# A change to a kernel

A Trainium2 kernel in raw Bass for eight cores. Each change is traced through the code before it is run; then its result is given, and at the end why.

## The inputs

From the reference program:

~~~python
kernel_name = 'mk_xattn_seq_d2_seqx_r4_d8e294'
~~~

The reference program's inputs, by name, type and shape, before any split over the cores:

~~~text
x: float32 [8, 256, 512]
ctx_2048: float32 [8, 256, 512]
L0_xattn_Wq: float32 [32, 256]
L0_xattn_bq: float32 [32]
L0_xattn_Wk: float32 [32, 256]
L0_xattn_bk: float32 [32]
L0_xattn_Wv: float32 [256, 256]
L0_xattn_bv: float32 [256]
L1_xattn_ln1_w: float32 [512]
L1_xattn_ln1_b: float32 [512]
L1_xattn_ln2_w: float32 [512]
L1_xattn_ln2_b: float32 [512]
L1_xattn_maa_x: float32 [512]
L1_xattn_maa_w1: float32 [512, 160]
L1_xattn_maa_w2: float32 [5, 32, 512]
L1_xattn_maa_stack: float32 [1, 5, 512]
L1_xattn_time_decay: float32 [512]
L1_xattn_td_w1: float32 [512, 64]
L1_xattn_td_w2: float32 [64, 512]
L1_xattn_u: float32 [32, 16, 1]
L1_xattn_Wr: float32 [512, 512]
L1_xattn_Wk: float32 [512, 512]
L1_xattn_Wv: float32 [512, 512]
L1_xattn_Wg: float32 [512, 512]
L1_xattn_Wo: float32 [512, 512]
L1_xattn_gn_w: float32 [512]
L1_xattn_gn_b: float32 [512]
L1_xattn_ffn_maa_k: float32 [512]
L1_xattn_ffn_maa_r: float32 [512]
L1_xattn_Wfk: float32 [512, 512]
L1_xattn_Wfr: float32 [512, 512]
L1_xattn_Wfv: float32 [512, 512]
~~~

## The kernel

This version passes the check below. Parts that the changes do not touch are left out, as marked.

~~~python
from contextlib import ExitStack
import concourse.bass as bass
from concourse import mybir
ALU = mybir.AluOpType
ACT = mybir.ActivationFunctionType
AX_X = mybir.AxisListType.X
F32 = mybir.dt.float32
NCORES = 8
P = 128
TOK, E = 256, 512
NH = 2
T = TOK // NH
NT = E // P
DQ = 32
H, D = 32, 16
SL = E // P
G = D // SL
DM, DD = 32, 64
NMIX = 5
MIX_K, MIX_W, MIX_V, MIX_R, MIX_G = range(NMIX)
ROW = TOK + 1
HROW = T + 1
HT = T // 2
# ... lines 24 to 29 left out
NCH = SL * G // GP
# ... lines 31 to 34 left out
VECS = ["ln1_w", "ln1_b", "maa_x", "time_decay", "u", "gn_w", "gn_b", "ln2_w", "ln2_b", "ffn_k", "ffn_r"]
IDENT0 = 0
BV0 = IDENT0 + P
VEC0 = BV0 + NH
MAA0 = VEC0 + len(VECS) * SL
CONST_W = MAA0 + NMIX * SL
HEADS_W = H + 2 * P
# ... lines 42 to 49 stand in the diff
_INS = ["wqk", "bqk", "ctx", "x", "wv", "consts", "heads", "state", "maa_w1", "maa_w2", "td_w1", "td_w2",
        "Wv", "Wk", "Wr", "Wg", "Wo", "Wfk", "Wfr", "Wfv"]
def xattn_rwkv_kernel(nc, io, out_dram):
    with ExitStack() as ctx:
        def sb(name, *shape):
            return ctx.enter_context(nc.sbuf_tensor(name, list(shape), F32))
        def sem(name):
            return ctx.enter_context(nc.semaphore(name))
# ... lines 58 to 70 left out
        w_proj = {n: sb(n, P, SL, SL, P) for n in ["Wr", "Wk", "Wv", "Wg", "Wfk"]}
# ... lines 72 to 74 left out
        vecs = {n: consts[:, VEC0 + i * SL:VEC0 + (i + 1) * SL] for i, n in enumerate(VECS)}
# ... lines 76 to 100 left out
        k_sb, v_sb, gate = (sb(n, P, SL, TOK) for n in ["k_sb", "v_sb", "gate"])
        w_tok1, k_mod = (x[:, :, :].rearrange("p a (c t) -> p (a c) t", t=TOK) for x in (x_in, ctx_in))
        pair_decay = sb("pair_decay", P, NH, SL, T1)
        bonus, bonus_v2 = exp_T[:, 0:2, :].rearrange("p a n -> p (a n)")[:, 0:SL * (T + HT)].rearrange("p (s t) -> p s t", t=T + HT), exp_sum[:, 0:SL * HT].rearrange("p (s t) -> p s t", t=HT)
# ... lines 105 to 116 left out
        xc, sx2 = xa, sx
        xk2, xr2 = ctx_in[:, :, :].rearrange("p a (c t) -> p (a c) t", t=TOK), x_in[:, :, :].rearrange("p a (c t) -> p (a c) t", t=TOK)
        shift_diff = sb("shift_diff", P, T)
        ffn_vecs, ffn_first = sb("ffn_vecs", P, 2, SL), sb("ffn_first", P, 3, SL)
# ... lines 121 to 127 left out
        shift_bank = wo_bank
# ... lines 129 to 131 left out
        def slots(ps):
            return ps[:, :].rearrange("p (s t) -> p s t", t=T)
        def toks(h):
            return slice(h * T, (h + 1) * T)
# ... lines 136 to 143 left out
        x_landed = [sem(f"x{c}_landed") for c in range(NH)]
        w_landed = {n: sem(f"{n}_landed") for n in ["Wv", "Wk", "Wr", "Wg", "Wo", "Wfk", "Wfr", "Wfv"]}
        spread_ready = sem("spread_ready")
        vrep_landed = [sem(f"vrep{gp}_landed") for gp in range(G // GP)]
        out_stored = sem("out_stored")
        consts_set = sem("consts_set")
        q_filled, k_filled, q_ready, k_ready_a, v0_filled, vT_ready = sem("q_filled"), sem("k_filled"), sem("q_ready"), sem("k_ready_a"), sem("v0_filled"), sem("vT_ready")
        scores_filled, max_ready, exp_ready, sum_inv_ready = sem("scores_filled"), sem("max_ready"), sem("exp_ready"), sem("sum_inv_ready")
        attn_ready, attnT_filled = sem("attn_ready"), sem("attnT_filled")
        attnT_ready = [sem(f"attnT{n}_ready") for n in range(NT)]
        attn_filled, x_mid_ready = sem("attn_filled"), sem("x_mid_ready")
        front_filled = sem("front_filled")
        stat_ready, mv_ready, lvar_ready, lrstd_ready, xn_ready = (sem(n) for n in ["stat_ready", "mv_ready", "lvar_ready", "lrstd_ready", "xn_ready"])
        xa_prev_ready = sem("xa_prev_ready")
        xa_ready, sx_ready, sx1_ready, sx1_scaled, xx1_ready = (sem(n) for n in ["xa_ready", "sx_ready", "sx1_ready", "sx1_scaled", "xx1_ready"])
        xx_ready, ha_ready, hb_ready = sem("xx_ready"), sem("ha_ready"), [sem(f"hb{h}_ready") for h in range(NH)]
        mixed = [sem(f"mixed{f}") for f in range(NMIX)]
        xm_ready = [sem(f"xm{f}_ready") for f in range(NMIX)]
        slot_mixed, xv_ready = sem("slot_mixed"), sem("xv_ready")
        tw_ready, rate_ready, decay_ready, first_decay_ready = sem("tw_ready"), sem("rate_ready"), sem("decay_ready"), sem("first_decay_ready")
        w_ready, pair_decay_ready, pair_decay0_ready = sem("w_ready"), sem("pair_decay_ready"), sem("pair_decay0_ready")
        k_ready, v_ready, k_second_ready = sem("k_ready"), sem("v_ready"), sem("k_second_ready")
        k_first0_ready, k_first_ready = sem("k_first0_ready"), sem("k_first_ready")
        gate_ready, gate_w_ready = sem("gate_ready"), sem("gate_w_ready")
        pool_kv_ready, added, pool_added = sem("pool_kv_ready"), sem("added"), sem("pool_added")
# ... lines 169 to 179 stand in the diff
        stat2_ready, mv2_ready, lvar2_ready, lrstd2_ready, xn2_ready = (sem(n) for n in [
            "stat2_ready", "mv2_ready", "lvar2_ready", "lrstd2_ready", "xn2_ready"])
        fk1_filled = sem("fk1_filled")
        xcT_filled, xc_ready, sx2_ready, xk2_ready, xr2_ready = (sem(n) for n in ["xcT_filled", "xc_ready", "sx2_ready", "xk2_ready", "xr2_ready"])
        relu_ready, kk_ready, fr_filled, th_ffn_ready, fv_filled, gated_ffn, out_ready = (sem(n) for n in [
            "relu_ready", "kk_ready", "fr_filled", "th_ffn_ready", "fv_filled", "gated_ffn", "out_ready"])
        DRAINED = {"xnT": (xa_ready, SL), "w1": (ha_ready, 1), "w1b": (hb_ready[0], 1), "k0": (k_second_ready, 1), "r": (prod_ready, NCH),
                   "td1": (tw_ready, 1), "td2": (rate_ready, SL), "g": (gate_ready, 1), "fk": (relu_ready, 1)}
        DRAINED.update({f"m{f}": (xm_ready[f], 1) for f in range(NMIX)})
        DRAINED.update({f"spread{g}": (spread_ready, g + 1) for g in range(G)})
        KEYS_READY = (2, 3)
        def drained(h, use):
            if use == "k":
                return k_second_ready, KEYS_READY[h]
# ... lines 194 to 197 left out
            if use == "m2":
                return (xm_ready[MIX_V], 1) if h > 0 else (slot_mixed, SL)
            if use == "w1" and h > 0:
# ... lines 201 to 203 left out
        def front_bank(h, use):
            return bank[FRONT_BANKS[h, use]]
        def filled(h, use):
            return AT[h, use] + 1
# ... lines 208 to 259 left out
        def _(pe):
# ... lines 261 to 341 left out
            def mix(h, *group):
                if MIX_G in group:
                    pe.wait_ge(hb_ready[h], 1)
                else:
                    pe.wait_ge(ha_ready, h + 1)
                if h > 0:
                    pe.wait_ge(hb_ready[1], 1)
                ps = [slots(claim(h, f"m{f}")) for f in group]
                for s in range(SL):
                    for f, of in zip(group, ps):
                        lo = f * DM % P
                        w2, hid = (maa_w2a, h_a) if f * DM < P else (maa_w2b, h_b)
                        last = mm(of[:, s, :], w2[lo:lo + DM, s, :], hid[lo:lo + DM, toks(h)], start=True, stop=True)
                        if s == SL - 1:
                            last.then_inc(front_filled, 1)
# ... lines 357 to 365 left out
            def project(h, use, name, f, outs=range(SL), last_part=True):
                pe.wait_ge(w_landed[name], 16)
                pe.wait_ge(xm_ready[f], h + 1 if f != MIX_V else 1)
                ps = slots(claim(h, use))
                for o in outs:
                    for s in range(SL):
                        last = mm(ps[:, o, :], w_proj[name][:, s, o, :], xm[f][:, s, :], start=(s == 0), stop=(s == SL - 1))
                if last_part:
                    last.then_inc(front_filled, 1)
            def spread(g):
                pe.wait_ge(v_ready, SL)
                ps = claim(0, f"spread{g}")
                for to in range(G):
                    last = mm(ps[H * to:H * (to + 1), :], ident[:, H * g:H * (g + 1)], v_sb[:, :, toks(0)], start=True, stop=True)
                last.then_inc(front_filled, 1)
            def td_hidden(h):
                pe.wait_ge(xm_ready[MIX_W], h + 1)
                ps = claim(h, "td1")
                for s in range(SL):
                    last = mm(ps[0:DD, 0:T], td_w1[:, s, :], xm[MIX_W][:, s, :], start=(s == 0), stop=(s == SL - 1))
                last.then_inc(front_filled, 1)
            def td_out(h):
                pe.wait_ge(tw_ready, h + 1)
                ps = slots(claim(h, "td2"))
                for s in range(SL):
                    last = mm(ps[:, s, :], td_w2[:, s, :], tw[:, toks(h)], start=True, stop=True)
                last.then_inc(front_filled, 1)
            def wkv_bonus(h):
                pe.wait_ge(w_heads, 16)
                pe.wait_ge(v_ready, SL + 1)
                pe.wait_ge(bonus_cross_ready, h + 1)
                for s in range(SL):
                    last = mm(head_bank[:, 0:T + HT], head_sum, bonus[:, s, :], start=(s == 0), stop=(s == SL - 1))
                last.then_inc(bonus_filled, 1)
            def wkv_reduce(h, s):
                pe.wait_ge(w_heads, 16)
                if s == 0:
# ... lines 403 to 409 stand in the diff
                    rows = states[:, buf(h, s * G // GP + g // GP), (g % GP) * SL:(g % GP + 1) * SL, :]
                    last = mm(reduce_bank[H * g:H * (g + 1), :], red, rows, start=(s == 0), stop=(s == SL - 1))
                last.then_inc(reduced, 1)
            def wkv_bonus_out(h):
                pe.wait_ge(bonus_v_ready, 2 * (h + 1))
                mm(reduce_bank[:, :], ident, bonus_v[:, :, toks(h)], start=False, stop=False)
                mm(seconds(slots(reduce_bank)), ident, bonus_v2[:, :, :], start=False, stop=False)
            def head_means(h, src, ready, ps, done):
                for s in range(SL):
                    pe.wait_ge(ready, h * SL + s // PAIR * PAIR + PAIR)
                    last = mm(ps, head_mean, src[:, s, toks(h)], start=(s == 0), stop=(s == SL - 1))
                last.then_inc(done, 1)
            def token_sum(ps, x, w, slots_of, first, last, cols=slice(0, E)):
# ... lines 423 to 425 left out
            def back_residual(h):
                if h > 0:
                    pe.wait_ge(xr2_ready, h * SL)
# ... lines 429 to 431 left out
            def back_bias(h, slots_of, cols=slice(0, E)):
# ... lines 433 to 435 left out
            def back_wo(h):
                for s in range(SL):
                    pe.wait_ge(normed, SL + s + 1 if h > 0 else SL)
                    last = mm(wo_bank[:, :], yw[:, s, toks(h)], w_tok["Wo"][:, s, :], start=False, stop=(s == SL - 1))
                last.then_inc(wo_filled, 1)
# ... lines 441 to 504 left out
            mix(0, MIX_V, MIX_W, MIX_K, MIX_R)
            fill(FILLS["mix"])
# ... lines 507 to 510 left out
            project(0, "k0", "Wk", MIX_K, range(0, 1))
# ... lines 512 to 515 left out
            project(0, "k", "Wk", MIX_K, range(1, SL))
            front_w1_gate()
            front_w1(1)
            mix(0, MIX_G)
            mix(1, MIX_V, MIX_K)
            project(0, "r", "Wr", MIX_R)
            project(1, "v", "Wv", MIX_V)
            mix(1, MIX_W, MIX_R)
            project(1, "k", "Wk", MIX_K)
            wkv_bonus(0)
            td_hidden(1)
# ... lines 527 to 551 stand in the diff
            back_residual(1)
            head_means(1, y, y_ready, mean_of, mean_filled)
            back_bias(1, range(0, 1))
            back_bias(1, range(1, 2), slice(0, E // 2))
            head_means(1, sq, sq_ready, var_of, var_filled)
            back_bias(1, range(1, 2), slice(E // 2, E))
            back_bias(1, range(2, SL))
            back_wo(1)
# ... lines 560 to 567 left out
        def _(dve):
            v = nc.vector
            def attention():
                dve.wait_ge(w_bqk, 16)
                dve.wait_ge(q_filled, 1)
                v.tensor_scalar(q_rep, q_bank[:, :], bqk[:, 0:1], None, ALU.add).then_inc(q_ready, 1)
# ... lines 574 to 593 left out
            def attention_residual(h):
                dve.wait_ge(w_const, 16)
                dve.wait_ge(attn_filled, h + 1)
                v.scalar_tensor_tensor(x_res[:, h, :], out_bank[h][:, :], bv[:, h:h + 1], x_in[:, h, :], ALU.add, ALU.add).then_inc(x_mid_ready, 1)
            def normalise(dst, h, mean, inv_std, done):
                v.tensor_scalar(dst[:, h, :].rearrange("p (s g h) -> p h g s", s=SL, g=G), x_res[:, h, :].rearrange("p (h g s) -> p h g s", s=SL, g=G),
                                mean, inv_std, ALU.subtract, ALU.mult).then_inc(done, 1)
            def front_ln(h):
# ... lines 602 to 606 left out
                v.tensor_scalar(ln_var[:, h:h + 1], ln_mv[:, h, 1:2], EPS, None, ALU.add).then_inc(lvar_ready, 1)
# ... lines 608 to 610 left out
            def front_tokens(h):
                dve.wait_ge(w_const, 16)
                dve.wait_ge(xa_prev_ready, 1)
                for s in range(SL):
                    now = xa[:, s, h * T + 1:(h + 1) * T + 1]
                    dve.wait_ge(xa_ready, s + 1)
                    v.tensor_tensor(sx[:, s, toks(h)], xa[:, s, h * T:(h + 1) * T], now, ALU.subtract).then_inc(sx_ready, 1)
                    dve.wait_ge(sx_ready, s + 1)
                    v.scalar_tensor_tensor(xx[:, s, :], sx[:, s, toks(h)], vecs["maa_x"][:, s:s + 1], now, ALU.mult, ALU.add).then_inc(xx_ready, 1)
# ... lines 620 to 631 stand in the diff
                x, ps = xm[MIX_V], slots(front_bank(0, "m2"))
                for s in range(SL):
                    v.scalar_tensor_tensor(x[:, s, :], ps[:, s, :], maa_stack[:, MIX_V, s:s + 1], sx[:, s, toks(0)], ALU.add, ALU.mult).then_inc(slot_mixed, 1)
                    dve.wait_ge(slot_mixed, s + 1)
                    v.tensor_tensor(x[:, s, :], x[:, s, :], xa[:, s, 1:T + 1], ALU.add).then_inc(xv_ready, 1)
            def first_decay():
                dve.wait_ge(w_ready, 1)
                v.tensor_tensor(pair_decay[:, 0, 0, 1:T1], firsts(w_tok1[:, 0:1, toks(0)])[:, 0, :], seconds(w_tok1[:, 0:1, toks(0)])[:, 0, :], ALU.mult).then_inc(pair_decay0_ready, 1)
# ... lines 640 to 642 left out
            def first_key():
                dve.wait_ge(w_ready, 1)
                dve.wait_ge(k_ready, 1)
                some = slice(0, 1)
                v.tensor_tensor(firsts(k_mod[:, some, toks(0)]), firsts(k_sb[:, some, toks(0)]), seconds(w_tok1[:, some, toks(0)]), ALU.mult).then_inc(k_first0_ready, 1)
            def decay_of_pairs(h):
                some = slice(1, SL) if h == 0 else slice(0, SL)
                dve.wait_ge(w_ready, 2 + h)
                v.tensor_tensor(pair_decay[:, h, some, 1:T1], firsts(w_tok1[:, some, toks(h)]), seconds(w_tok1[:, some, toks(h)]), ALU.mult).then_inc(pair_decay_ready, 1)
            def wkv_bonus(h):
                dve.wait_ge(k_ready, KEYS_READY[h])
                dve.wait_ge(front_filled, filled(h, "r"))
# ... lines 655 to 662 stand in the diff
                dve.wait_ge(bonus_cross_ready, h + 1)
                dve.wait_ge(w_ready, 2 + h)
                ps = slots(front_bank(h, "r"))
                v.tensor_tensor(seconds(ps), seconds(ps), firsts(w_tok1[:, :, toks(h)]), ALU.mult).then_inc(r_mod_ready, 1)
            def wkv_bonus_v(h):
                dve.wait_ge(bonus_filled, h + 1)
                if h > 0:
                    dve.wait_ge(reduced, SL)
                c_row = head_bank[:, 0:T].unsqueeze(1).to_broadcast([P, SL, T])
                v.tensor_tensor(bonus_v[:, :, toks(h)], v_sb[:, :, toks(h)], c_row, ALU.mult).then_inc(bonus_v_ready, 1)
                c_row = head_bank[:, T:T + HT].unsqueeze(1).to_broadcast([P, SL, HT])
                v.tensor_tensor(bonus_v2[:, :, :], firsts(v_sb[:, :, toks(h)]), c_row, ALU.mult).then_inc(bonus_v_ready, 1)
            def wkv_kv(h, c):
                s, gp = divmod(c, G // GP)
                dve.wait_ge(k_second_ready, 1)
                dve.wait_ge(k_first0_ready, 1)
                dve.wait_ge(spread_ready, GP * (gp + 1))
                v.tensor_tensor(*kv_operands(h, c), ALU.mult).then_inc(kv_ready, 1)
            def wkv_add(h, c):
                dve.wait_ge(kv_ready, c + 1)
                v.tensor_tensor(*add_operands(h, c), ALU.add).then_inc(added, 1)
            def wkv_scan(h, c):
                n = h * SL + c // (G // GP)
# ... lines 686 to 727 left out
            def back_scale(h):
# ... lines 729 to 732 left out
                if h == 0:
                    r_row = rstd_of.unsqueeze(1).to_broadcast([P, SL, T])
                    v.tensor_tensor(slots(reduce_bank), yw[:, :, toks(h)], r_row, ALU.mult).then_inc(scaled, 1)
                    dve.wait_ge(scaled, 1)
                    dve.wait_ge(gate_b_ready, SL)
                    v.tensor_tensor(yw[:, :, toks(h)], slots(reduce_bank), gate_b[:, :, toks(h)], ALU.add).then_inc(normed, SL)
                    return
                for s in range(SL):
                    v.tensor_tensor(yw[:, s, toks(h)], yw[:, s, toks(h)], rstd_of, ALU.mult).then_inc(normed, 1)
            def back_ln(h):
                dve.wait_ge(wo_filled, h + 1)
                v.bn_stats(ln2_stat[:, h, :], wo_bank[:, :]).then_inc(stat2_ready, 1)
                dve.wait_ge(stat2_ready, h + 1)
                v.bn_aggr(ln2_mv[:, h, :], ln2_stat[:, h, :]).then_inc(mv2_ready, 1)
                dve.wait_ge(mv2_ready, h + 1)
                v.tensor_scalar(ln2_var[:, h:h + 1], ln2_mv[:, h, 1:2], EPS, None, ALU.add).then_inc(lvar2_ready, 1)
# ... lines 749 to 751 left out
                normalise(xn2, h, ln2_mv[:, h, 0:1], ln2_rstd[:, h:h + 1], xn2_ready)
            def back_keys(h):
                for s in range(SL):
                    now, n = xc[:, s, h * T + 1:(h + 1) * T + 1], s + 1
                    dve.wait_ge(xc_ready, 1 + h * SL + n)
# ... lines 757 to 770 stand in the diff
                for s in range(SL):
                    v.scalar_tensor_tensor(xr2[:, s, toks(h)], sx2[:, s, toks(h)], vecs["ffn_r"][:, s:s + 1], now[:, s, :], ALU.mult, ALU.add).then_inc(xr2_ready, 1)
            def back_out(h):
                dve.wait_ge(th_ffn_ready, h + 1)
                for c, cols in enumerate(FV_COLS):
                    n = h * len(FV_COLS) + c + 1
                    dve.wait_ge(fv_filled, n)
                    v.scalar_tensor_tensor(th_ffn[:, h, cols], th_ffn[:, h, cols], 1.0, fv_bank[c][:, 0:cols.stop - cols.start], ALU.add, ALU.mult).then_inc(gated_ffn, 1)
                    dve.wait_ge(gated_ffn, n)
                    v.scalar_tensor_tensor(x_res[:, h, cols], th_ffn[:, h, cols], 0.5, x_res[:, h, cols], ALU.mult, ALU.add).then_inc(out_ready, 1)
# ... lines 781 to 793 left out
            mix(0, MIX_W)
            mix(0, MIX_K)
            front_ln_apply(1)
            mix(0, MIX_R)
# ... lines 798 to 806 left out
            mix(1, MIX_V)
            mix(1, MIX_K)
            wkv_bonus(0)
            wkv_receptance(0)
            wkv_scan(0, 2)
            mix(0, MIX_G)
            wkv_scan(0, 3)
            mix(1, MIX_W)
            wkv_prod(0, 0, 2)
            mix(1, MIX_R)
            wkv_bonus_v(0)
            wkv_prod(0, 2, 2)
            wkv_scan(0, 4)
            wkv_scan(0, 5)
            wkv_prod(0, 4, 2)
            decay_of_pairs(1)
# ... lines 823 to 828 stand in the diff
            back_centre(0)
            wkv_scan(1, 1)
# ... lines 831 to 845 stand in the diff
            wkv_scan(1, 7)
            wkv_prod(1, 7)
            back_centre(1)
            back_weight(1)
            back_scale(1)
            back_ln(1)
# ... lines 852 to 857 left out
        def _(act):
# ... lines 859 to 868 left out
            def value_copy(c):
                act.wait_ge(v0_filled, 2 * c + 2)
                a(vT[:, 2 * c:2 * c + 2, :].rearrange("p m c -> p (m c)"), value_bank[c][:, :], ACT.Copy).then_inc(vT_ready, 1)
# ... lines 872 to 877 left out
            def front_xa(h):
                act.wait_ge(front_filled, filled(h, "xnT"))
                ps = slots(front_bank(h, "xnT"))
                for s in range(SL):
                    a(xa[:, s, h * T + 1:(h + 1) * T + 1], ps[:, s, :], ACT.Identity, bias=vecs["ln1_b"][:, s:s + 1], scale=vecs["ln1_w"][:, s:s + 1]).then_inc(xa_ready, 1)
            def front_h(h):
                act.wait_ge(front_filled, filled(h, "w1"))
                ps = front_bank(h, "w1")
# ... lines 886 to 888 left out
            def front_h_gate():
                act.wait_ge(front_filled, filled(0, "w1b"))
                a(h_b[:, toks(0)], front_bank(0, "w1b")[DD:DD + DM, 0:T], ACT.Tanh).then_inc(hb_ready[0], 1)
            def td_hidden(h):
                act.wait_ge(front_filled, filled(h, "td1"))
                a(tw[:, toks(h)], front_bank(h, "td1")[0:DD, 0:T], ACT.Tanh).then_inc(tw_ready, 1)
            def td_rate(h, s):
                act.wait_ge(front_filled, filled(h, "td2"))
                if h > 0:
                    act.wait_ge(w_ready, 2)
                a(rate[:, s, :], slots(front_bank(h, "td2"))[:, s, :], ACT.Exp, bias=vecs["time_decay"][:, s:s + 1]).then_inc(rate_ready, 1)
            def td_token(h, some):
                act.wait_ge(rate_ready, h * SL + some.stop)
                a(w_tok1[:, some, toks(h)], rate[:, some, :], ACT.Exp, scale=-1.0).then_inc(w_ready, 1)
            def td_decay(h, s):
# ... lines 904 to 910 stand in the diff
            def shift_scale():
                act.wait_ge(sx1_ready, 1)
                for s in range(SL):
                    a(xx1[:, s, :], sx[:, s, toks(1)], ACT.Copy, scale=vecs["maa_x"][:, s:s + 1]).then_inc(sx1_scaled, 1)
            def evacuate(h, use, dst, ready):
                act.wait_ge(front_filled, filled(h, use))
                a(dst[:, :, toks(h)], slots(front_bank(h, use)), ACT.Copy).then_inc(ready, 1)
            def spread(g):
                act.wait_ge(front_filled, filled(0, f"spread{g}"))
                a(vrep[:, g, :, toks(0)], slots(front_bank(0, f"spread{g}")), ACT.Copy).then_inc(spread_ready, 1)
            def first_values():
                for o in range(SL):
                    act.wait_ge(front_filled, filled(0, f"v{o}"))
                    a(v_sb[:, o, toks(0)], front_bank(0, f"v{o}")[:, 0:T], ACT.Copy).then_inc(v_ready, 1)
            def keys(h, use, some):
                act.wait_ge(front_filled, filled(h, use))
                ps = slots(front_bank(h, use))[:, some, :]
                a(k_sb[:, some, toks(h)], ps, ACT.Copy).then_inc(k_ready, 1)
                a(seconds(k_mod[:, some, toks(h)]), seconds(ps), ACT.Copy).then_inc(k_second_ready, 1)
            def front_gate(h):
                act.wait_ge(front_filled, filled(h, "g"))
                a(gate[:, :, toks(h)], slots(front_bank(h, "g")), ACT.Silu).then_inc(gate_ready, 1)
            def gate_affine(h):
                act.wait_ge(gate_ready, h + 1)
                act.wait_ge(front_filled, filled(1, "w1"))
                for s in range(SL):
                    a(gate_w[:, s, toks(h)], gate[:, s, toks(h)], ACT.Copy, scale=vecs["gn_w"][:, s:s + 1]).then_inc(gate_w_ready, 1)
                act.wait_ge(gate_w_ready, (h + 1) * SL)
                for s in range(SL):
                    a(gate_b[:, s, toks(h)], gate[:, s, toks(h)], ACT.Copy, scale=vecs["gn_b"][:, s:s + 1]).then_inc(gate_b_ready, 1)
            def wkv_finish(h):
                act.wait_ge(reduced, (h + 1) * SL)
                for q in range(0, SL, PAIR):
                    a(y[:, q:q + PAIR, toks(h)], slots(reduce_bank)[:, q:q + PAIR, :], ACT.Copy).then_inc(y_ready, PAIR)
            def back_x1(h):
                act.wait_ge(stat2_ready, h + 1)
                a(x_res[:, h, :], wo_bank[:, :], ACT.Copy).then_inc(x1_ready, 1)
            def back_square(h):
                for q in range(0, SL, PAIR):
                    act.wait_ge(centred, h * SL + q + PAIR)
                    of = slots(reduce_bank)[:, q:q + PAIR, :] if h == 0 else y[:, q:q + PAIR, toks(h)]
                    a(sq[:, q:q + PAIR, toks(h)], of, ACT.Square).then_inc(sq_ready, PAIR)
            def bring_sqrt():
                a(wait_col[:, :], eps_col[:, :], ACT.Sqrt)
# ... lines 955 to 960 stand in the diff
                act.wait_ge(neg_mean2_ready, 1)
                act.wait_ge(lrstd2_ready, h + 1)
                a(ln2_shift[:, :], ln2_neg_mean[:, :], ACT.Copy, scale=ln2_rstd[:, h:h + 1]).then_inc(mean2_scaled, 1)
# ... lines 964 to 969 stand in the diff
                    a(xc[:, :, 0], prev_ffn, ACT.Copy).then_inc(xc_ready, 1)
                for s in range(SL):
                    a(xc[:, s, h * T + 1:(h + 1) * T + 1], slots(xcT_bank)[:, s, :], ACT.Identity, bias=vecs["ln2_b"][:, s:s + 1], scale=vecs["ln2_w"][:, s:s + 1])\
                        .then_inc(xc_ready, 1)
            def back_kk(h):
                if h == 0:
                    act.wait_ge(front_filled, filled(h, "fk"))
                    a(kk[h], slots(front_bank(h, "fk")), ACT.Relu).then_inc(relu_ready, 1)
# ... lines 978 to 985 left out
            def back_th(h):
                act.wait_ge(fr_filled, h + 1)
                act.wait_ge(weighted, NH)
                a(th_ffn[:, h, :], fr_bank[h][:, :], ACT.Tanh, scale=0.5).then_inc(th_ffn_ready, 1)
# ... lines 990 to 1004 left out
            td_token(0, slice(0, 1))
            keys(0, "k0", slice(0, 1))
# ... lines 1007 to 1011 left out
            for s in range(1, SL):
                td_rate(0, s)
            td_token(0, slice(1, SL))
            keys(0, "k", slice(1, SL))
# ... lines 1016 to 1025 stand in the diff
            td_token(1, slice(0, SL))
            td_decay(1, 0)
            front_gate(0)
            gate_affine(0)
            td_decay(1, 1)
            wkv_finish(0)
            bring_sqrt()
# ... lines 1033 to 1044 stand in the diff
            back_square(1)
            back_gstd(1)
            back_th(0)
            back_x1(1)
            back_xc(1)
# ... lines 1050 to 1052 left out
        def _(pool):
            g_ = nc.gpsimd
            def ln_power(h, var, rstd_col, lvar_s, lrstd_s):
                pool.wait_ge(lvar_s, h + 1)
                g_.tensor_tensor(rstd_col[:, h:h + 1], var[:, h:h + 1], half_neg[:, 0:1], ALU.pow).then_inc(lrstd_s, 1)
            def row0_first():
                g_.tensor_copy(pairs[:, :, :, 0], state0.rearrange("p (c r) -> p c r", r=CROWS)).then_inc(row0_ready, 1)
            def row0(c):
                pool.wait_ge(prod_ready, c + 2)
                g_.tensor_copy(pairs[:, c:c + 2, :, 0], pairs[:, c:c + 2, :, HT]).then_inc(row0_ready, 1)
            def keys(h):
                some = slice(1, SL) if h == 0 else slice(0, SL)
                pool.wait_ge(k_ready, KEYS_READY[h])
                pool.wait_ge(w_ready, 2 + h)
                g_.tensor_tensor(firsts(k_mod[:, some, toks(h)]), firsts(k_sb[:, some, toks(h)]), seconds(w_tok1[:, some, toks(h)]), ALU.mult).then_inc(k_first_ready, 1)
            def products(h, c):
                s, gp = divmod(c, G // GP)
                if h == 0 and s == 0:
                    pool.wait_ge(k_first0_ready, 1)
                    pool.wait_ge(k_second_ready, 1)
                else:
                    pool.wait_ge(k_first_ready, h + 1)
                    pool.wait_ge(k_second_ready, KEYS_READY[h])
                if h == 0:
                    pool.wait_ge(spread_ready, GP * (gp + 1))
                else:
                    pool.wait_ge(vrep_landed[gp], 16 * GP * G)
                earlier = h * NCH + c - DVE_KV
                if earlier > 0:
                    pool.wait_ge(pool_added, earlier)
                g_.tensor_tensor(*kv_operands(h, c), ALU.mult).then_inc(pool_kv_ready, 1)
            def add(h, c):
                pool.wait_ge(pool_kv_ready, h * NCH + c + 1 - DVE_KV)
                if h > 0:
                    pool.wait_ge(row0_ready, 1 + c // 2 + 1)
                g_.tensor_tensor(*add_operands(h, c), ALU.add).then_inc(pool_added, 1)
            def ffn_scales():
                for i, n in enumerate(["ffn_k", "ffn_r"]):
                    g_.tensor_tensor(ffn_vecs[:, i, :], vecs[n], vecs["ln2_w"], ALU.mult).then_inc(ffn_vecs_ready, 1)
            def first_token():
                pool.wait_ge(xc_ready, 1 + SL)
                g_.tensor_tensor(ffn_first[:, 0, :], xc[:, :, 0], xc[:, :, 1], ALU.subtract).then_inc(sx2_first_ready, 1)
                pool.wait_ge(sx2_first_ready, 1)
                for i, n in enumerate(["ffn_k", "ffn_r"]):
                    g_.tensor_tensor(ffn_first[:, 1 + i, :], ffn_first[:, 0, :], vecs[n], ALU.mult).then_inc(first_scaled, 1)
# ... lines 1098 to 1103 stand in the diff
            def front_input():
                pool.wait_ge(sx1_scaled, SL)
                g_.tensor_tensor(xx1[:, :, :], xx1[:, :, :], xa[:, :, T + 1:2 * T + 1], ALU.add).then_inc(xx1_ready, 1)
            pool.wait_ge(consts_set, CONSTS_SET)
            for n in range(NT):
                pool.wait_ge(sum_inv_ready, n + 1)
                g_.tensor_scalar(exp_n[:, n, :], exp_n[:, n, :], sum_inv[:, n:n + 1], 1.0, ALU.mult, ALU.mult).then_inc(attn_ready, 1)
# ... lines 1111 to 1114 left out
            g_.tensor_tensor(shift_diff[:, 1:T], ident[:, 0:T - 1], ident[:, 1:T], ALU.subtract).then_inc(shift_diff_ready, 1)
# ... lines 1116 to 1121 left out
            for c in range(2, NCH):
                products(0, c)
                add(0, c)
            keys(1)
            for c in range(0, 6):
                products(1, c)
                if c % 2 == 0:
# ... lines 1129 to 1140 stand in the diff
    import concourse.bacc as bacc
    from concourse import mybir as _mybir
    from concourse.bass_utils import run_bass_kernel_spmd as run
    def t(name):
        return np.asarray(inputs[name])
    def channels(w, axis):
        shape = w.shape
        w = w.reshape(shape[:axis] + (H, G, SL) + shape[axis + 1:]).swapaxes(axis, axis + 1)
# ... lines 1149 to 1176 left out
    for core in range(NCORES):
# ... lines 1178 to 1187 left out
~~~

## The check

Each version is built for the chip and then run in the instruction-level simulator with its race detector on. The run must end, and the outputs must be finite and agree with the reference within bounds. A version can fail by a data race, a semaphore race, a deadlock, NaN or inf, wrong values, a read of memory that it has not written, or a refusal by the build. The simulator fills memory that was never written with NaN and refuses most reads of bytes that still belong to an earlier tile.

## Change 1, to the kernel above

~~~diff
--- before.py
+++ after.py
@@ -42,8 +42,8 @@
 STATE_W = SL * D + 2 * SL
 FRONT_BANKS = {(0, "xnT"): 0, (0, "w1"): 1, (0, "m2"): 2, (0, "m1"): 6, (0, "m0"): 0, (0, "m3"): 5, (0, "v0"): 1, (0, "v1"): 3, (0, "v2"): 4, (0, "v3"): 7,
                (0, "td1"): 2, (0, "spread0"): 1, (0, "td2"): 2, (0, "k0"): 6, (0, "spread1"): 3, (1, "xnT"): 0, (0, "spread2"): 4, (0, "spread3"): 6,
-               (0, "k"): 2, (0, "w1b"): 6, (1, "w1"): 0, (0, "m4"): 6, (1, "m2"): 2, (1, "m0"): 0, (0, "r"): 7, (1, "v"): 4,
-               (1, "m1"): 2, (1, "m3"): 0, (1, "k"): 6, (1, "td1"): 2, (1, "td2"): 0, (1, "r"): 2, (0, "g"): 6, (1, "m4"): 0, (1, "g"): 0, (0, "fk"): 0}
+               (0, "k"): 1, (0, "w1b"): 6, (1, "w1"): 0, (0, "m4"): 6, (1, "m2"): 2, (1, "m0"): 0, (0, "r"): 7, (1, "v"): 4,
+               (1, "m1"): 2, (1, "m3"): 0, (1, "k"): 3, (1, "td1"): 2, (1, "td2"): 0, (0, "g"): 6, (1, "r"): 2, (1, "m4"): 0, (1, "g"): 0, (0, "fk"): 0}
 FRONT = list(FRONT_BANKS)
 AT = {use: i for i, use in enumerate(FRONT)}
 FILLS = {"load": 8, "shift": 4, "h": 2, "mix": 7}
@@ -169,11 +169,13 @@
         kv_ready, row0_ready, scanned, prod_ready, reduced = (sem(n) for n in [
             "kv_ready", "row0_ready", "scanned", "prod_ready", "reduced"])
         bonus_ready, bonus_filled, bonus_v_ready, y_ready = sem("bonus_ready"), sem("bonus_filled"), sem("bonus_v_ready"), sem("y_ready")
+        uk_ready = sem("uk_ready")
         bonus_cross_ready, r_mod_ready = sem("bonus_cross_ready"), sem("r_mod_ready")
         mean_filled, centred, sq_ready, var_filled, gstd_ready, grstd_ready = (sem(n) for n in [
             "mean_filled", "centred", "sq_ready", "var_filled", "gstd_ready", "grstd_ready"])
         weighted, normed, gated, wo_filled, x1_ready = (sem(n) for n in ["weighted", "normed", "gated", "wo_filled", "x1_ready"])
         gate_b_ready = sem("gate_b_ready")
+        xr2_scaled = sem("xr2_scaled")
         scaled, ffn_vecs_ready, first_scaled, first_added = sem("scaled"), sem("ffn_vecs_ready"), sem("first_scaled"), sem("first_added")
         shift_diff_ready, shift_filled, sx2_first_ready = sem("shift_diff_ready"), sem("shift_filled"), sem("sx2_first_ready")
         neg_mean2_ready, mean2_scaled = sem("neg_mean2_ready"), sem("mean2_scaled")
@@ -403,7 +405,7 @@
                     if h > 0:
                         pe.wait_ge(normed, SL)
                     else:
-                        pe.wait_ge(spread_ready, G)
+                        pe.wait_ge(k_second_ready, KEYS_READY[1])
                 for g in range(G):
                     if g % GP == 0:
                         pe.wait_ge(prod_ready, h * NCH + (s * G + g) // GP + 1)
@@ -527,25 +529,25 @@
             wkv_reduce(0, 0)
             td_out(1)
             wkv_bonus_out(0)
+            project(0, "g", "Wg", MIX_G)
             wkv_reduce(0, 1)
             project(1, "r", "Wr", MIX_R)
-            project(0, "g", "Wg", MIX_G)
+            mix(1, MIX_G)
             wkv_reduce(0, 2)
             wkv_reduce(0, 3)
             back_residual(0)
             head_means(0, y, y_ready, mean_of, mean_filled)
-            mix(1, MIX_G)
+            project(1, "g", "Wg", MIX_G, range(0, 1), last_part=False)
             head_means(0, sq, sq_ready, var_of, var_filled)
+            project(1, "g", "Wg", MIX_G, range(1, SL))
+            back_wo(0)
+            wkv_bonus(1)
             wkv_reduce(1, 0)
-            back_wo(0)
-            project(1, "g", "Wg", MIX_G, range(0, 3), last_part=False)
+            wkv_bonus_out(1)
             back_xcT(0)
             back_shift(0)
-            project(1, "g", "Wg", MIX_G, range(3, SL))
-            wkv_bonus(1)
             wkv_reduce(1, 1)
             back_fk(range(0, SL))
-            wkv_bonus_out(1)
             wkv_reduce(1, 2)
             back_fr(0)
             wkv_reduce(1, 3)
@@ -620,12 +622,14 @@
             def mix(h, f):
                 if h > 0:
                     dve.wait_ge(sx1_ready, 1)
+                ps = slots(front_bank(h, f"m{f}"))
                 dve.wait_ge(front_filled, filled(h, f"m{f}"))
-                ps = slots(front_bank(h, f"m{f}"))
                 for s in range(SL):
                     v.scalar_tensor_tensor(ps[:, s, :], ps[:, s, :], maa_stack[:, f, s:s + 1], sx[:, s, toks(h)], ALU.add, ALU.mult).then_inc(mixed[f], 1)
                 done = h + 1 if f != MIX_V else 1
                 dve.wait_ge(mixed[f], done * SL)
+                if (h, f) == (1, MIX_G):
+                    dve.wait_ge(front_filled, filled(0, "g"))
                 v.tensor_tensor(xm[f][:, :, :], ps, xa[:, :, h * T + 1:(h + 1) * T + 1], ALU.add).then_inc(xm_ready[f], 1)
             def mix_values():
                 dve.wait_ge(front_filled, filled(0, "m2"))
@@ -655,8 +659,8 @@
                 if h > 0:
                     dve.wait_ge(bonus_filled, h)
                 ps = slots(front_bank(h, "r"))
-                for s in range(SL):
-                    v.scalar_tensor_tensor(bonus[:, s, 0:T], ps[:, s, :], vecs["u"][:, s:s + 1], k_sb[:, s, toks(h)], ALU.mult, ALU.mult).then_inc(bonus_ready, 1)
+                dve.wait_ge(uk_ready, (h + 1) * SL)
+                v.tensor_tensor(bonus[:, :, 0:T], ps, bonus[:, :, 0:T], ALU.mult).then_inc(bonus_ready, SL)
                 v.tensor_tensor(bonus[:, :, T:T + HT], seconds(ps), firsts(k_sb[:, :, toks(h)]), ALU.mult).then_inc(bonus_cross_ready, 1)
             def wkv_receptance(h):
                 dve.wait_ge(bonus_ready, (h + 1) * SL)
@@ -757,14 +761,12 @@
                     v.tensor_tensor(sx2[:, s, toks(h)], xc[:, s, h * T:(h + 1) * T], now, ALU.subtract).then_inc(sx2_ready, 1)
                     dve.wait_ge(sx2_ready, n)
                     v.scalar_tensor_tensor(xk2[:, s, toks(h)], sx2[:, s, toks(h)], vecs["ffn_k"][:, s:s + 1], now, ALU.mult, ALU.add).then_inc(xk2_ready, 1)
-            def back_inputs():
+            def back_first_keys():
                 dve.wait_ge(shift_filled, 1)
                 dve.wait_ge(ffn_vecs_ready, 2)
-                ps = slots(shift_bank)
                 dve.wait_ge(xc_ready, 1 + SL)
-                for x, by, ready in ((xk2, 0, xk2_ready), (xr2, 1, xr2_ready)):
-                    for s in range(SL):
-                        v.scalar_tensor_tensor(x[:, s, 1:T], ps[:, s, 1:T], ffn_vecs[:, by, s:s + 1], xc[:, s, 2:T + 1], ALU.mult, ALU.add).then_inc(ready, 1)
+                for s in range(SL):
+                    v.scalar_tensor_tensor(xk2[:, s, 1:T], slots(shift_bank)[:, s, 1:T], ffn_vecs[:, 0, s:s + 1], xc[:, s, 2:T + 1], ALU.mult, ALU.add).then_inc(xk2_ready, 1)
             def back_receptance(h):
                 now = xc[:, :, h * T + 1:(h + 1) * T + 1]
                 dve.wait_ge(sx2_ready, SL)
@@ -823,6 +825,7 @@
             wkv_scan(0, 6)
             wkv_scan(0, 7)
             wkv_prod(0, 6, 2)
+            mix(1, MIX_G)
             wkv_bonus(1)
             wkv_receptance(1)
             wkv_scan(1, 0)
@@ -831,15 +834,14 @@
             back_weight(0)
             back_scale(0)
             wkv_prod(1, 0, 2)
-            mix(1, MIX_G)
             wkv_scan(1, 2)
+            back_ln(0)
             wkv_scan(1, 3)
-            back_ln(0)
+            wkv_bonus_v(1)
             wkv_prod(1, 2, 2)
             wkv_scan(1, 4)
+            back_first_keys()
             wkv_scan(1, 5)
-            back_inputs()
-            wkv_bonus_v(1)
             wkv_prod(1, 4, 2)
             wkv_scan(1, 6)
             wkv_prod(1, 6)
@@ -904,7 +906,7 @@
                 n = h * SL + s
                 act.wait_ge(pair_decay_ready, h + 1)
                 if n == 1:
-                    act.wait_ge(spread_ready, 1)
+                    act.wait_ge(k_second_ready, KEYS_READY[0])
                 if n >= 2:
                     act.wait_ge(scanned, (n - 1) * (G // GP) * GP)
                 a(decay_rows(n), pair_decay[:, h, s, :].unsqueeze(1).to_broadcast([P, SROWS, T1]), ACT.Copy).then_inc(decay_ready, 1)
@@ -955,6 +957,12 @@
             def back_gstd(h):
                 act.wait_ge(var_filled, h + 1)
                 a(rstd[:, toks(h)], var_of, ACT.Sqrt, bias=eps_col[:, 0:1]).then_inc(gstd_ready, 1)
+            def bonus_keys(h, some):
+                act.wait_ge(k_ready, KEYS_READY[h] if some.stop == SL else 1)
+                if h > 0:
+                    act.wait_ge(bonus_filled, h)
+                for s in range(some.start, some.stop):
+                    a(bonus[:, s, 0:T], k_sb[:, s, toks(h)], ACT.Copy, scale=vecs["u"][:, s:s + 1]).then_inc(uk_ready, 1)
             def back_apply(h):
                 act.wait_ge(mv2_ready, h + 1)
                 a(ln2_neg_mean[:, :], ln2_mv[:, h, 0:1], ACT.Copy, scale=-1.0).then_inc(neg_mean2_ready, 1)
@@ -964,6 +972,10 @@
                 act.wait_ge(mean2_scaled, 1)
                 a(xn2[:, h, :].rearrange("p (s g h) -> p h g s", s=SL, g=G), wo_bank[:, :].rearrange("p (h g s) -> p h g s", s=SL, g=G),
                   ACT.Identity, bias=ln2_shift[:, 0:1], scale=ln2_rstd[:, h:h + 1]).then_inc(xn2_ready, 1)
+            def back_scale_shift():
+                act.wait_ge(xk2_ready, SL)
+                for s in range(SL):
+                    a(xr2[:, s, 1:T], slots(shift_bank)[:, s, 1:T], ACT.Copy, scale=ffn_vecs[:, 1, s:s + 1]).then_inc(xr2_scaled, 1)
             def back_xc(h):
                 act.wait_ge(xcT_filled, h + 1)
                 if h == 0:
@@ -1016,10 +1028,12 @@
             front_h_gate()
             front_h(1)
             td_decay(0, 1)
+            bonus_keys(0, slice(0, SL))
             td_decay(0, 2)
             evacuate(1, "v", v_sb, v_ready)
             td_decay(0, 3)
             keys(1, "k", slice(0, SL))
+            bonus_keys(1, slice(0, SL))
             td_hidden(1)
             for s in range(SL):
                 td_rate(1, s)
@@ -1033,12 +1047,13 @@
             back_square(0)
             back_gstd(0)
             td_decay(1, 2)
-            td_decay(1, 3)
+            front_gate(1)
+            gate_affine(1)
             back_x1(0)
             back_apply(0)
+            td_decay(1, 3)
             back_xc(0)
-            front_gate(1)
-            gate_affine(1)
+            back_scale_shift()
             back_kk(0)
             bring_sqrt()
             wkv_finish(1)
@@ -1098,6 +1113,9 @@
                 pool.wait_ge(first_scaled, 2)
                 for i, x in enumerate([xk2, xr2]):
                     g_.tensor_tensor(x[:, :, 0], ffn_first[:, 1 + i, :], xc[:, :, 1], ALU.add).then_inc(first_added, 1)
+            def receptance_add():
+                pool.wait_ge(xr2_scaled, SL)
+                g_.tensor_tensor(xr2[:, :, 1:T], xr2[:, :, 1:T], xc[:, :, 2:T + 1], ALU.add).then_inc(xr2_ready, SL)
             def front_shift():
                 pool.wait_ge(xa_ready, NH * SL)
                 g_.tensor_tensor(sx[:, :, toks(1)], xa[:, :, T:2 * T], xa[:, :, T + 1:2 * T + 1], ALU.subtract).then_inc(sx1_ready, 1)
@@ -1129,12 +1147,13 @@
                     row0(c)
                 add(1, c)
             ln_power(0, ln2_var, ln2_rstd, lvar2_ready, lrstd2_ready)
-            for c in range(6, 8):
-                products(1, c)
-                if c % 2 == 0:
-                    row0(c)
-                add(1, c)
+            products(1, 6)
+            row0(6)
+            add(1, 6)
             first_token()
+            products(1, 7)
+            add(1, 7)
+            receptance_add()
             ln_power(1, ln2_var, ln2_rstd, lvar2_ready, lrstd2_ready)
 def kernel(**inputs):
     import numpy as np
~~~

### Trace

1. Hunks in order.
 - `FRONT_BANKS`: (0,"k") moves from bank 2 to 1, (1,"k") from bank 6 to 3, and (0,"g") is listed before (1,"r").
 - New semaphores `uk_ready` and `xr2_scaled`.
 - `wkv_reduce(0,0)` waits `k_second_ready` 3 in place of `spread_ready` G.
 - PE order: g0, mix G(1), g1, `back_wo(0)`, `wkv_bonus(1)` and `wkv_bonus_out(1)` come earlier.
 - DVE `mix`: one extra wait. `wkv_bonus`: four fused ops become one in-place `tensor_tensor` on `bonus`.
 - `back_inputs` becomes `back_first_keys` (xk2 only). The DVE order changes.
 - ACT: `td_decay` n==1 waits `k_second_ready` 2. `bonus_keys` and `back_scale_shift` are new. `front_gate(1)` and `gate_affine(1)` move earlier, and `td_decay(1,3)` moves later.
 - Pool: `receptance_add` is new and `first_token` is placed between chunks 6 and 7.

2. Front counter. `filled` is `AT[h, use] + 1`, so dictionary order must equal PE fill order. After `project(1,"k")`, PE issues td1(1), td2(1), g0, r1, m4(1), g1, fk. The dictionary reads `(1,"td1"), (1,"td2"), (0,"g"), (1,"r"), (1,"m4"), (1,"g"), (0,"fk")`. They match. The split g1 call still increments once, through `last_part=False` on range(0,1).

3. Bank 1. Its previous user is spread0, drained at `spread_ready` 1; (0,"k") follows. The body of `claim` is left out, but it goes by `drained`. The n==1 wait on `spread_ready` 1 suggests that `decay_rows(1)` lies there. ACT now waits `k_second_ready` 2, which `keys(0,"k")` raises after both of its reads of the bank. `td_decay(0,1)` follows `keys(0,"k")` on ACT's strict FIFO queue, so this cannot block.

4. Bank 3. spread1 drains, then (1,"k") fills. Does `reduce_bank` overwrite undrained keys? `k_second_ready` counts k0=1, k(0)=2, k(1)=3, and `KEYS_READY[1]` is 3, so `wkv_reduce(0,0)` waits for them. The dropped `spread_ready` wait is implied, since ACT's spread copies must already have happened for `prod_ready` and the key copies. If `head_bank` is one of the moved banks, `wkv_bonus(0)` still waits `v_ready` SL+1, raised by `evacuate(1,"v")` after `keys(0,"k")`.

5. Banks 2 and 6 lose a user each. m2(1) now follows td2(0), drained by `rate_ready`; g0 in bank 6 follows m4(0), drained by `xm_ready[4]`. PE m4(1) in bank 0 follows td2(1), drained by eight `rate_ready`, which ACT reaches below.

6. `bonus_keys(0)`: it waits `k_ready` 2 and writes `bonus[:, s, 0:T]`; four increments give `uk_ready` 4. DVE waits `(h + 1) * SL` = 4, then multiplies by r. The operands are one PSUM input `ps` and one SBUF input, which is legal. `bonus` aliases `exp_T`. Further aliases on lines 105 to 116 are left out and are not guessed at. Attention's PE reads of `exp_T` precede the front fills that ACT has awaited.

7. Can `bonus_keys(1)` overwrite h=0 data? It waits `bonus_filled` 1, that is, after PE read `bonus`. PE had waited for `bonus_cross_ready` 1, behind the DVE in-place write. `uk_ready` 5 to 8 therefore cannot meet the h=0 wait. The values are u·k·r as before, and `bonus_ready` still adds 4.

8. Cycle over `bonus_keys`? ACT runs `td_decay(0,1)`, `bonus_keys(0)`, `td_decay(0,2)` (scanned 4), `evacuate(1,"v")`, `td_decay(0,3)` (scanned 8). DVE needs `uk_ready` 4 for `wkv_bonus(0)`, and scans (0,2) and (0,3) follow it. PE `wkv_bonus(0)` needs `v_ready` 5 and precedes `td_hidden(1)`. ACT's `bonus_keys(1)` needs `bonus_filled` 1, which needs nothing later on ACT. `wkv_reduce(0,0)` needs `keys(1,"k")`, which needs `project(1,"k")`, earlier on PE. No cycle.

9. mix G(1). PE issues it after r1 and needs `td_rate(1)`, which is behind `td_out(1)`. DVE runs it after `wkv_prod(0,6,2)`. PE `wkv_reduce(0,3)` needs those products, not the reverse. Overwriting `xm[MIX_G]` is held by `filled(0,"g")`, and m4(1) is filled later still.

10. Middle section. PE: means(0), g1 part, var(0), g1 rest, `back_wo(0)` (normed 4), `wkv_bonus(1)` (`bonus_cross_ready` 2), `wkv_reduce(1,0)` (`prod_ready` 9 and 10), `wkv_bonus_out(1)` (`bonus_v_ready` 4). DVE gives these in turn: `wkv_bonus(1)`, `back_scale(0)`, `wkv_prod(1,0,2)`, scan(1,2), `back_ln(0)`, scan(1,3), `wkv_bonus_v(1)`. The last waits `bonus_filled` 2 and `reduced` 4, both ahead of PE's wait on it. `wkv_bonus(1)` may share a bank with the mean or variance, but `normed` comes after both have been consumed. `wkv_bonus_out(1)` has `start=False` and follows reduce s=0, which starts every quadrant; s=1 to 3 then accumulate.

11. ACT tail. `td_decay(1,2)` waits scanned 20, through scan(1,1), which precedes `back_scale(0)` on DVE. `front_gate(1)` waits g1. `back_apply(0)` waits Pool's `ln_power(0)` after add(1,5), whose `row0(4)` waits `prod_ready` 6, long met. `td_decay(1,3)` waits scanned 24, through scan(1,3). DVE reaches it after `back_ln(0)`, whose visible needs are `wo_filled` 1 and its own steps; lines 749 to 751 are left out. Then `back_xc(0)` runs.

12. `back_first_keys` needs `shift_filled` and `xc_ready` 5. scan(1,4), ahead of it, needs decay n=6, already made, and Pool add(1,4). `back_scale_shift` waits `xk2_ready` 4. This separates the DVE and ACT reads of `shift_bank`, so no PSUM collision arises, and it also orders the `ffn_vecs` writes, since DVE waited `ffn_vecs_ready` 2.

13. `xr2` is the bytes of `w_tok1`. Does ACT overwrite live decays? It writes tokens 1:T of half 0. The half-0 readers are `decay_of_pairs(0)`, `first_key`, `wkv_receptance(0)` and Pool `keys(0)`, all upstream of scans that DVE completed before `xk2_ready`. Similarly `xk2` covers half 0 of `k_mod`, last read by the h=0 products, while the h=1 products read `toks(1)`.

14. `receptance_add`: shapes are [128,4,127] for `xr2[:, :, 1:T]` and `xc[:, :, 2:T + 1]`, all SBUF, so GpSimd may run it. Each Q7 core keeps its own partitions. It waits `xr2_scaled` 4 and adds SL to `xr2_ready`. `first_token` writes column 0 only. `first_token` waits for `xc_ready` 5, whose chain does not need chunk 7, so chunk 7 may follow it.

15. The next `wo_bank` write is `back_residual(1)`, which waits `xr2_ready` 4. That can come only after the ACT reads. `back_receptance(1)` increments depend on `back_wo(1)`, later on PE, so they cannot meet that wait. The removed DVE read of `shift_bank` is replaced by this chain.

16. `gate_affine(1)` earlier: it waits `gate_ready` 2, behind g1, so sx, xa and `xm[MIX_G]` have already been read. Its destinations are declared in left-out lines. `back_fk` in bank 0 waits for g drained at `gate_ready` 2, now earlier on ACT.

17. Weighing: every traced wait has an earlier source, and the counts match. The riskiest new access is ACT's read of `shift_bank` and overwrite of `xr2`; `act.wait_ge(xk2_ready, SL)` and the `xr2_ready` wait in `back_residual` close it. What remains is aliasing in lines left out, for `bonus`, `bonus_v` and the gate buffers. The forecast is a pass.

Verdict before the run: it passes the check (chance of passing: 82 in 100).

### Result

The version passed the check. It also gave the right result on a Trainium2 chip.

## Why change 1 passed

A near version failed with a data race:

~~~text
RaceCondition: Single-core race (core 0)
WRITE(xm4) without proper synchronization with prior op READ(xm4) which is PE instruction #296, but this WRITE is only synchronized with PE instructions through #279.
Prior Instruction I-516 :  PE Matmult out=[dt.float32@bank6_set+384:[[512, 128], [1, 128]]] in=[dt.float32@xm4_set:[[512, 128], [1, 128]], dt.float32@Wg_set+384:[[2048, 128], [1, 128]]] start_tensor_calc=True stop_tensor_calc=False tile_size=(128, 128) tile_position=(0, 0) 
[cut]
~~~

From that version to this one (the hunks that bear on the fault; 14 others are left out):

~~~diff
--- before.py
+++ after.py
@@ -44,5 +44,5 @@
                (0, "td1"): 2, (0, "spread0"): 1, (0, "td2"): 2, (0, "k0"): 6, (0, "spread1"): 3, (1, "xnT"): 0, (0, "spread2"): 4, (0, "spread3"): 6,
                (0, "k"): 1, (0, "w1b"): 6, (1, "w1"): 0, (0, "m4"): 6, (1, "m2"): 2, (1, "m0"): 0, (0, "r"): 7, (1, "v"): 4,
-               (1, "m1"): 2, (1, "m3"): 0, (1, "k"): 6, (1, "td1"): 2, (1, "td2"): 0, (1, "r"): 2, (1, "m4"): 0, (0, "g"): 6, (1, "g"): 0, (0, "fk"): 0}
+               (1, "m1"): 2, (1, "m3"): 0, (1, "k"): 3, (1, "td1"): 2, (1, "td2"): 0, (0, "g"): 6, (1, "r"): 2, (1, "m4"): 0, (1, "g"): 0, (0, "fk"): 0}
 FRONT = list(FRONT_BANKS)
 AT = {use: i for i, use in enumerate(FRONT)}
@@ -528,9 +530,9 @@
             td_out(1)
             wkv_bonus_out(0)
+            project(0, "g", "Wg", MIX_G)
             wkv_reduce(0, 1)
             project(1, "r", "Wr", MIX_R)
             mix(1, MIX_G)
             wkv_reduce(0, 2)
-            project(0, "g", "Wg", MIX_G)
             wkv_reduce(0, 3)
             back_residual(0)
@@ -621,10 +623,12 @@
                 if h > 0:
                     dve.wait_ge(sx1_ready, 1)
+                ps = slots(front_bank(h, f"m{f}"))
                 dve.wait_ge(front_filled, filled(h, f"m{f}"))
-                ps = slots(front_bank(h, f"m{f}"))
                 for s in range(SL):
                     v.scalar_tensor_tensor(ps[:, s, :], ps[:, s, :], maa_stack[:, f, s:s + 1], sx[:, s, toks(h)], ALU.add, ALU.mult).then_inc(mixed[f], 1)
                 done = h + 1 if f != MIX_V else 1
                 dve.wait_ge(mixed[f], done * SL)
+                if (h, f) == (1, MIX_G):
+                    dve.wait_ge(front_filled, filled(0, "g"))
                 v.tensor_tensor(xm[f][:, :, :], ps, xa[:, :, h * T + 1:(h + 1) * T + 1], ALU.add).then_inc(xm_ready[f], 1)
             def mix_values():
~~~

The place most easily broken is the reuse of `xm[MIX_G]`: the second half's mix overwrites the buffer that `project(0, "g", "Wg", MIX_G)` still reads. `project` reads `xm[f]` for all four output slots, and its only increment of `front_filled` comes on the last matmul. The passing version puts that projection before `wkv_reduce(0, 1)`, ahead of `mix(1, MIX_G)` on PE, lists `(0, "g")` before `(1, "r")`, and has DVE run `dve.wait_ge(front_filled, filled(0, "g"))` before the `tensor_tensor` into `xm[f]`.

In the near version PE issued `mix(1, MIX_G)` first and the g projection after `wkv_reduce(0, 2)`, with `(1, "m4")` before `(0, "g")` in the table. DVE's wait for m4 then said nothing about the projection. The message names exactly this: a WRITE of xm4 against the PE read in a matmult with `xm4_set` and `Wg_set`, output in bank6, ordered with PE only through #279 while the read is #296.

In the passing order the m4 count is later than the g count, so DVE's first `front_filled` wait in `mix` already covers the projection; the added wait states the same order again. The rule, that a write must be ordered after the earlier read, comes from the message. That PE matmuls complete in program order is stated by the Trainium skill's TensorE page.

The trace in hindsight. Step 9 decided it: "held by `filled(0,"g")`, and m4(1) is filled later still" is the true reason.

False in part: step 13, whose list of the half-0 readers of `w_tok1` leaves out `first_decay`, which reads `w_tok1[:, 0:1, toks(0)]`. Its call stands in left-out lines, and the result shows that the new write to `xr2` does not race with it.

Steps 3 to 5 rested on the left-out `claim` and on partly printed `drained`; steps 6, 16 and 17 left aliases of `bonus`, `bonus_v` and the gate buffers open, and step 11 left lines 749 to 751 open. The result settles that none of these gives a race, a deadlock or a wrong value in this version, and the chip also gave the right result.

To carry over. When a projection and the next half's mix share one operand buffer and their order on PE moves, check that the count the overwriting engine waits for comes after the last matmul that reads the buffer, in both the PE order and the fill table.
